# A change to a kernel

A Trainium2 kernel in Tile for eight cores. Each change is traced through the code before it is run; then its result is given, and at the end why.

## The inputs

From the reference program:

~~~python
kernel_name = 'mk_seq_postln_d1_jaxref_r4_19c1e3'
~~~

The reference program's inputs, by name, type and shape, before any split over the cores:

~~~text
L0_attn_x: bfloat16 [4, 1024, 512]
L0_attn_w_qkv: bfloat16 [512, 6144]
L0_attn_w_o: bfloat16 [2048, 512]
L0_ffn_router_w: bfloat16 [32, 512]
L0_ffn_e_bias: bfloat16 [32]
L0_ffn_W_gate: bfloat16 [32, 512, 256]
L0_ffn_W_up: bfloat16 [32, 512, 256]
L0_ffn_W_down: bfloat16 [32, 256, 512]
L0_ffn_shared_gate: bfloat16 [512, 512]
L0_ffn_shared_up: bfloat16 [512, 512]
L0_ffn_shared_down: bfloat16 [512, 512]
~~~

## The kernel

This version passes the check below. Parts that the changes do not touch are left out, as marked.

~~~python
import numpy as np
import ml_dtypes
import concourse.bass as bass
import concourse.tile as tile
from concourse import mybir
_N_CORES = 8
F32 = mybir.dt.float32
BF = mybir.dt.bfloat16
I32 = mybir.dt.int32
U32 = mybir.dt.uint32
ALU = mybir.AluOpType
ACT = mybir.ActivationFunctionType
AX = mybir.AxisListType
GROUPS = [list(range(8))]
ALL8 = ("core_a", "core_b", "hbm")
B, S, D = 4, 1024, 512
NH, DH = 16, 128
E, K, I = 32, 4, 256
CAP = 160
SCALE_QK = 1.0 / float(np.sqrt(np.float32(DH)))
def input_shard_spec():
    return {
        "L0_ffn_W_gate": (ALL8, None, None),
        "L0_ffn_W_up": (ALL8, None, None),
        "L0_ffn_W_down": (ALL8, None, None),
    }
def _consts():
# ... lines 28 to 31 left out
    c["upper"] = (t[:, None] <= t[None, :]).astype(np.float32).astype(bf)
    pb, pj, pr = t // 32, (t % 32) // 8, t % 8
    blk = pb * 8 + pr
    c["tri"] = ((pj[:, None] == pj[None, :]) & (blk[:, None] < blk[None, :])).astype(np.float32).astype(bf)
    sl = np.arange(640)
# ... lines 37 to 40 left out
    c["iota32"] = np.tile(np.arange(32, dtype=np.float32), (128, 1))
# ... lines 42 to 45 left out
    c["iota128"] = np.tile(np.arange(128, dtype=np.float32), (128, 1)).astype(bf)
    c["jrow"] = np.repeat((pj[:, None] == np.arange(4)[None, :]).astype(np.float32), 128, 1).astype(bf)
    c["pidx"] = np.arange(128, dtype=np.float32)[:, None]
    c["cbase"] = np.tile((e // 4 * 128).astype(np.float32), (128, 1))
# ... lines 50 to 66 left out
def _weave(main, *fills):
    for step, _ in enumerate(main):
        for start, per, g in fills:
            if step >= start:
                for _ in range(per):
                    next(g, None)
def _drain(*gens):
    live = list(gens)
    while live:
        for g in list(live):
            try:
                next(g)
            except StopIteration:
                live.remove(g)
def _seq(*parts):
    for p in parts:
        if callable(p):
            p = p()
        if p is not None and hasattr(p, "__next__"):
            yield from p
        else:
            yield
def _wait(n):
    for _ in range(n):
        yield
def kernel(tc: tile.TileContext, ins: dict, outs: list) -> None:
# ... lines 93 to 102 left out
    x1_dram = nc.dram_tensor("x1_all", [B * S, D], BF)
    y_dram = [nc.dram_tensor(f"y_all{i}", [E * CAP, D], BF) for i in range(3)]
    from contextlib import ExitStack
    with ExitStack() as st:
        cp = st.enter_context(tc.tile_pool(name="const", bufs=1))
        wp = st.enter_context(tc.tile_pool(name="wts", bufs=1))
        big = st.enter_context(tc.tile_pool(name="big", bufs=1))
        sm = st.enter_context(tc.tile_pool(name="small", bufs=2))
        keep = st.enter_context(tc.tile_pool(name="keep", bufs=1))
        psS = st.enter_context(tc.tile_pool(name="psS", bufs=2, space=bass.MemoryType.PSUM))
        psO = st.enter_context(tc.tile_pool(name="psO", bufs=1, space=bass.MemoryType.PSUM))
        psM = st.enter_context(tc.tile_pool(name="psM", bufs=2, space=bass.MemoryType.PSUM))
        def pipeline(slow):
            def cload(name, shape, dt, src=None):
                t = cp.tile(shape, dt, name="c_" + name)
                nc.sync.dma_start(out=t[:], in_=cd[name][:, :] if src is None else src)
                return t
            ident = cload("ident", [128, 128], BF)
            xn0 = big.tile([128, 8, D], BF, name="xn", tag="xn", bufs=2)
# ... lines 122 to 124 left out
            wq_sb = wp.tile([128, 4, 2, 256], BF, name="wq_sb")
# ... lines 126 to 128 left out
            xown = keep.tile([128, B, D], BF, name="xown")
            nc.scalar.dma_start(out=xown[:], in_=x[:, bass.ds(pid_act * 128, 128), :].rearrange("b p d -> p b d"))
            ones1 = cload("ones1", [128, 1], F32)
            wv_sb = big.tile([128, 4, 2048], BF, name="wv_sb", tag="wvx", bufs=1)
# ... lines 133 to 135 left out
            wo_sb = wp.tile([128, 16, D], BF, name="wo_sb")
# ... lines 137 to 139 left out
            rwn = big.tile([32, D], BF, name="rwn", tag="pr", bufs=8)
# ... lines 141 to 143 left out
            ebb = cp.tile([128, 32], BF, name="ebb")
            nc.sync.dma_start(out=ebb[:], in_=eb.rearrange("(o e) -> o e", o=1).broadcast_to([128, 32]))
            mhalf = cp.tile([128, 1], F32, name="mhalf")
# ... lines 147 to 160 left out
            rwT = wp.tile([128, 4, 32], BF, name="rwT")
            def load_router():
                ps = psM.tile([128, 4, 32], BF, name="pm")
                for c in range(4):
                    nc.tensor.transpose(ps[:, c, :], rwn[:, c * 128:(c + 1) * 128], ident[:32, :32])
                nc.vector.tensor_copy(rwT[:], ps[:])
            def load_T(w, name, dst):
                n = big.tile([128, 4, 512], BF, name="wnat", tag="xn", bufs=2)
                nc.sync.dma_start(out=n[:], in_=w.rearrange("(c p) d -> p c d", p=128))
                t = wp.tile([128, 4, 512], BF, name=name)
                dst.append(t)
                yield from _wait(6)
                for dk in range(4):
                    p = psM.tile([128, 512], BF, name="pm")
                    for ik in range(4):
                        nc.tensor.transpose(p[:, ik * 128:(ik + 1) * 128], n[:, ik, dk * 128:(dk + 1) * 128], ident[:])
                    nc.vector.tensor_copy(t[:, dk, :], p[:])
                    yield
            wd_sb = wp.tile([128, 4, 2, 512], BF, name="wd_sb")
            def load_experts():
                wgu = big.tile([128, 2, 4, 4, 256], BF, name="wgu", tag="wvx", bufs=1)
                wg_sb, wu_sb = wgu[:, 0], wgu[:, 1]
                for j in range(4):
                    nc.sync.dma_start(out=wg_sb[:, j], in_=wg[j].rearrange("(c p) i -> p c i", p=128))
                    nc.sync.dma_start(out=wu_sb[:, j], in_=wu[j].rearrange("(c p) i -> p c i", p=128))
                    nc.sync.dma_start(out=wd_sb[:, j], in_=wd[j].rearrange("(c p) d -> p c d", p=128))
                return wg_sb, wu_sb
            carry = [keep.tile([32, 1], F32, name=f"carry{b}") for b in range(B + 1)]
            nc.vector.memset(carry[0][:], 0.0)
            dtab = keep.tile([128, 128], BF, name="dtab")
            nc.vector.memset(dtab[:], 0.0)
            wts_k, row_k, x1s_k = [], [], []
            xTs = [big.tile([128, 8, 4, 128], BF, name="xT", bufs=2) for b in range(1)]
            def ev(i):
                return nc.vector.tensor_copy if i % 2 else nc.scalar.copy
            def transpose_x0():
                xT = xTs[0]
                for n in range(8):
                    p = psM.tile([128, 512], BF, name="pm")
                    for c in range(4):
                        nc.tensor.transpose(p[:, c * 128:(c + 1) * 128], xn0[:, n, c * 128:(c + 1) * 128], ident[:])
                    ev(n)(xT[:, n, :, :], p[:].rearrange("p (c t) -> p c t", c=4))
            xoT = keep.tile([128, B, 4, 128], BF, name="xoT")
            def transpose_own():
                for b in range(B):
                    p = psM.tile([128, 512], BF, name="pm")
                    for c in range(4):
                        nc.tensor.transpose(p[:, c * 128:(c + 1) * 128], xown[:, b, c * 128:(c + 1) * 128], ident[:])
                    nc.vector.tensor_copy(xoT[:, b, :, :], p[:].rearrange("p (c t) -> p c t", c=4))
            def gather_xT(b):
                xT = big.tile([128, 8, 4, 128], BF, name="xT", bufs=2)
                xTs.append(xT)
                with tc.collective(replica_groups=GROUPS, stream="x", shared_outs=[xT[:]], sems=1) as cc:
                    (s,) = cc.sems
                    inc = cc.remote_dma_broadcast_einops(xT[:], xoT[:, b], remote_sem=s, repeat="R p c f -> S p R c f")
                    cc.wait_inc(s, inc, acquire=[xT[:]])
            vT = big.tile([128, B, 2, 8, 128], F32, name="vT", bufs=1)
            def project_v():
                for c16 in range(16):
                    r, h = c16 // 2, c16 % 2
                    p = psM.tile([128, 512], F32, name="pm")
                    for c in range(4):
                        nc.tensor.matmul(p[:].rearrange("p (b t) -> p b t", b=B), wv_sb[:, c, c16 * 128:(c16 + 1) * 128],
                                         xoT[:, :, c, :], start=(c == 0), stop=(c == 3))
                    ev(c16)(vT[:, :, h, r, :], p[:].rearrange("p (b t) -> p b t", b=B))
                    yield
            qks = {}
            def project(b):
                xT = xTs[b]
                qks[b] = {}
                for h in range(2):
                    for s2 in (1, 0):
                        t = qks[b][h, s2] = big.tile([128, S], BF, name="qk", bufs=8)
                        for half in range(2):
                            p = psM.tile([128, 512], F32, name="pm")
# ... lines 236 to 243 left out
            def scores(b, h, qt):
                p = psS.tile([128, S], F32, name="S")
                for half in range(2):
                    nc.tensor.matmul(p[:, half * 512:(half + 1) * 512], qks[b][h, 0][:, qt * 128:(qt + 1) * 128],
                                     qks[b][h, 1][:, half * 512:(half + 1) * 512], start=True, stop=True)
                return p
            accs = []
            c4s, rsums = {}, {}
            def attend(b):
                c4 = c4s[b] = big.tile([128, 8, 4], BF, name="c4", bufs=2)
                rs = sm.tile([128, 2, 8], F32, name="rsum")
                rb = sm.tile([128, 2, 8], BF, name="rb")
                prs, cps = {}, {}
                def colsum(h, qt):
                    if qt == 0:
                        cps[h] = psO.tile([128, 8, 8], F32, name="cps")
                    for kt in range(8):
                        nc.tensor.matmul(cps[h][:, qt, kt:kt + 1], prs[h, qt][:, kt * 128:(kt + 1) * 128],
                                         rb[:, h, qt:qt + 1], start=True, stop=True)
                    if qt == 7:
                        cs = sm.tile([128, 8], F32, name="cs")
                        nc.vector.reduce_sum(cs[:], cps[h][:].rearrange("p q k -> p k q"), axis=AX.X)
                        nc.vector.tensor_copy(c4[:, :, h], cs[:])
                        nc.vector.tensor_tensor(c4[:, :, 2 + h], cs[:], c4[:, :, h], op=ALU.subtract)
                def recip(h, qt):
                    with nc.allow_low_precision(reason="the reciprocal row sums are matmul operands"):
                        nc.vector.reciprocal(rb[:, h, qt:qt + 1], rs[:, h, qt:qt + 1])
                steps = [(h, qt) for h in range(2) for qt in range(8)]
                LAG = 4
                for i, (h, qt) in enumerate(steps):
                    p = scores(b, h, qt)
                    pr = prs[h, qt] = big.tile([128, S], BF, name="pr", tag="pr", bufs=8)
                    if slow:
                        m = sm.tile([128, 1], F32, name="slow_m")
                        nc.vector.reduce_max(m[:], p[:], axis=AX.X)
                        nm = sm.tile([128, 1], F32, name="slow_nm")
                        nc.vector.tensor_scalar(nm[:], m[:], -SCALE_QK, None, op0=ALU.mult)
                        nc.scalar.activation(pr[:], p[:], ACT.Exp, bias=nm[:], scale=SCALE_QK, accum_out=rs[:, h, qt:qt + 1])
                    else:
                        nc.scalar.activation(pr[:], p[:], ACT.Exp, scale=SCALE_QK, accum_out=rs[:, h, qt:qt + 1])
                    if i >= LAG:
                        colsum(*steps[i - LAG])
                    if i >= 2:
                        recip(*steps[i - 2])
                    yield
                for i in range(LAG):
                    if i < 2:
                        recip(*steps[14 + i])
                    colsum(*steps[16 - LAG + i])
                rsums[b] = rs
            def count_safe(b):
                rs = rsums[b]
                ok = sm.tile([128, 16], F32, name="ok")
                ok2 = sm.tile([128, 16], F32, name="ok2")
                cnt = sm.tile([128, 1], F32, name="okc")
                rf = rs[:].rearrange("p h q -> p (h q)")
                nc.vector.tensor_scalar(ok[:], rf, float(2.0 ** -60), None, op0=ALU.is_ge)
                nc.vector.scalar_tensor_tensor(ok2[:], rf, float(2.0 ** 60), ok[:], op0=ALU.is_le, op1=ALU.mult,
                                               accum_out=cnt[:])
                acc = keep.tile([128, 4], F32, name=f"okacc{b}")
                if b == 0:
                    nc.vector.tensor_copy(acc[:], cnt[:].broadcast_to([128, 4]))
                else:
                    nc.vector.tensor_tensor(acc[:], accs[b - 1][:], cnt[:].broadcast_to([128, 4]), op=ALU.add)
                accs.append(acc)
            def exchange_c(b):
                c4 = c4s[b]
                p = psM.tile([4, 8, 128], BF, name="pm")
                for kt in range(8):
                    nc.tensor.transpose(p[:, kt, :], c4[:, kt, :], ident[:])
                cs = sm.tile([4, 8, 128], BF, name="csend", bufs=1)
                nc.vector.tensor_copy(cs[:, 0:4], p[:, 0:4])
                nc.scalar.copy(cs[:, 4:8], p[:, 4:8])
                crecv = sm.tile([4, 8, 128], BF, name="crecv")
                with tc.collective(replica_groups=GROUPS, stream="c", shared_outs=[crecv[:]], sems=1) as cc:
                    (s,) = cc.sems
                    inc = cc.remote_dma_broadcast_einops(crecv[:], cs[:], remote_sem=s, rearrange="R p S f -> S p R f")
                    cc.wait_inc(s, inc, acquire=[crecv[:]])
                crs[b] = crecv
            def exchange_flags():
                pf = psM.tile([4, 1], F32, name="pm")
                nc.tensor.matmul(pf[:], accs[3][:], ones1[:], start=True, stop=True)
                fs = sm.tile([4, 8, 8], BF, name="fsend", bufs=1)
                nc.vector.tensor_scalar(fs[:], pf[:].unsqueeze(2).broadcast_to([4, 8, 8]), 2048.0 * B - 0.5, None, op0=ALU.is_lt)
                frecv = sm.tile([4, 8, 8], BF, name="frecv", bufs=1)
                with tc.collective(replica_groups=GROUPS, stream="c", shared_outs=[frecv[:]], sems=1) as cc:
                    (s,) = cc.sems
                    inc = cc.remote_dma_broadcast_einops(frecv[:], fs[:], remote_sem=s, rearrange="R p S f -> S p R f")
                    cc.wait_inc(s, inc, acquire=[frecv[:]])
                return frecv
            def layernorm_stats(t):
                stt = sm.tile([128, 6], F32, name="bnst")
                nc.vector.bn_stats(stt[:], t)
                mv = sm.tile([128, 2], F32, name="bnmv")
                nc.vector.bn_aggr(mv[:], stt[:])
                ve = sm.tile([128, 1], F32, name="bnve")
                nc.vector.tensor_scalar(ve[:], mv[:, 1:2], 1e-5, None, op0=ALU.add)
                y = sm.tile([128, 1], F32, name="bny")
                sh = sm.tile([128, 1], I32, name="bnsh")
                nc.vector.tensor_scalar(sh[:], ve[:].bitcast(I32), 1, None, op0=ALU.logical_shift_right)
                nc.vector.tensor_scalar(y[:].bitcast(I32), sh[:], -1.0, float(0x5F3759DF), op0=ALU.mult, op1=ALU.add)
                for c in (3.0, 12.0, 768.0):
                    z = sm.tile([128, 1], F32, name="bnz")
                    nc.vector.scalar_tensor_tensor(z[:], y[:], ve[:], y[:], op0=ALU.mult, op1=ALU.mult)
                    y2 = sm.tile([128, 1], F32, name="bny")
                    nc.vector.scalar_tensor_tensor(y2[:], z[:], c, y[:], op0=ALU.subtract, op1=ALU.mult)
                    y = y2
                rs = sm.tile([128, 1], F32, name="bnrs")
                nc.vector.tensor_scalar(rs[:], y[:], -1.0 / 8192.0, None, op0=ALU.mult)
                return mv, rs
            def tokens(b):
                while b not in crs:
                    yield
                crecv = crs[b]
                vc = [big.tile([128, 8, 128], BF, name="vc", tag="pr", bufs=8) for _ in range(2)]
                pa = psO.tile([128, 512], F32, name="pa")
                for i in range(5):
                    if i < 4:
                        h, half = i // 2, i % 2
                        p = psM.tile([128, 4, 128], F32, name="pm")
                        nc.tensor.matmul(p[:], hsel[:, h, :], crecv[:, half * 4:(half + 1) * 4, :], start=True, stop=True)
                        nc.vector.tensor_tensor(vc[h][:, half * 4:(half + 1) * 4, :], p[:], vT[:, b, h, half * 4:(half + 1) * 4, :], op=ALU.mult)
                    if i >= 1:
                        h, half = (i - 1) // 2, (i - 1) % 2
                        for r in range(half * 4, half * 4 + 4):
                            nc.tensor.matmul(pa[:], vc[h][:, r, :], wo_sb[:, 2 * r + h, :],
                                             start=(i == 1 and r == 0), stop=(i == 4 and r == 7))
                    yield
                t = sm.tile([128, D], F32, name="tsum", bufs=1)
                nc.vector.tensor_tensor(t[:], pa[:], xown[:, b, :], op=ALU.add)
                mv, rs = layernorm_stats(t[:])
                nmr = sm.tile([128, 1], F32, name="x1nmr", bufs=1)
                nc.vector.scalar_tensor_tensor(nmr[:], mv[:, 0:1], -1.0, rs[:], op0=ALU.mult, op1=ALU.mult)
                x1h = sm.tile([128, D], BF, name="x1h")
                nc.scalar.activation(x1h[:], t[:], ACT.Identity, bias=nmr[:], scale=rs[:])
                x1 = keep.tile([128, D], F32, name=f"x1s{b}")
                nc.vector.tensor_scalar(x1[:], t[:], mv[:, 0:1], rs[:], op0=ALU.subtract, op1=ALU.mult)
                x1l = sm.tile([128, D], BF, name="x1l", bufs=1)
                nc.vector.tensor_tensor(x1l[:], x1[:], x1h[:], op=ALU.subtract)
                yield from _wait(lat["ln"])
                p = psM.tile([128, 8, 128], BF, name="pm")
                for c in range(4):
                    nc.tensor.transpose(p[:, c, :], x1h[:, c * 128:(c + 1) * 128], ident[:])
                for c in range(4):
                    nc.tensor.transpose(p[:, 4 + c, :], x1l[:, c * 128:(c + 1) * 128], ident[:])
                exchange_x1(b, dict(x1h=x1h))
                x1T = keep.tile([128, 4, 128], BF, name=f"x1T{b}")
                nc.vector.tensor_copy(x1T[:], p[:, 0:4, :])
                x1lT = sm.tile([128, 4, 128], BF, name="x1lT", bufs=1)
                nc.scalar.copy(x1lT[:], p[:, 4:8, :])
                yield from _wait(1)
                pl = psM.tile([128, 32], F32, name="pm")
                for c in range(8):
                    nc.tensor.matmul(pl[:], (x1T if c < 4 else x1lT)[:, c % 4, :], rwT[:, c % 4, :], start=(c == 0), stop=(c == 7))
                yield
                ex = sm.tile([128, 32], F32, name="r_ex")
                nc.scalar.activation(ex[:], pl[:], ACT.Exp, scale=-1.0)
                nc.vector.tensor_scalar(ex[:], ex[:], 1.0, None, op0=ALU.add)
                sc0 = sm.tile([128, 32], F32, name="r_sc0")
                nc.vector.reciprocal(sc0[:], ex[:])
                sc = sm.tile([128, 32], F32, name="r_sc")
                nc.vector.tensor_tensor(sc[:], sc0[:], ebb[:], op=ALU.add)
                v4 = sc[:].rearrange("p (g c) -> p g c", c=4)
                pr6 = sm.tile([128, 8, 6], F32, name="r_p6", bufs=1)
                nc.vector.tensor_tensor(pr6[:, :, 0:3], v4[:, :, 0:3], v4[:, :, 1:4], op=ALU.add)
                nc.vector.tensor_tensor(pr6[:, :, 3:5], v4[:, :, 0:2], v4[:, :, 2:4], op=ALU.add)
                nc.vector.tensor_tensor(pr6[:, :, 5], v4[:, :, 0], v4[:, :, 3], op=ALU.add)
                gs = sm.tile([128, 8], F32, name="r_gs")
                nc.vector.reduce_max(gs[:], pr6[:], axis=AX.X)
                yield
                g8 = sm.tile([128, 8], F32, name="r_g8")
                gi = sm.tile([128, 8], U32, name="r_gi")
                nc.vector.max(g8[:], gs[:])
                nc.vector.max_index(gi[:], g8[:], gs[:])
                g3 = sm.tile([128, 8, 3], F32, name="r_g3", bufs=1)
                nc.vector.tensor_tensor(g3[:], iota32[:, 0:8].unsqueeze(2).broadcast_to([128, 8, 3]),
                                        gi[:, 0:3].unsqueeze(1).broadcast_to([128, 8, 3]), op=ALU.is_equal)
                gm = sm.tile([128, 8], F32, name="r_gm")
                nc.vector.reduce_sum(gm[:], g3[:], axis=AX.X)
                mk = sm.tile([128, 32], F32, name="r_mk")
                nc.vector.tensor_tensor(mk[:].rearrange("p (g c) -> p g c", c=4), sc[:].rearrange("p (g c) -> p g c", c=4),
                                        gm[:].unsqueeze(2).broadcast_to([128, 8, 4]), op=ALU.mult)
                yield
                m8 = sm.tile([128, 8], F32, name="r_m8")
                mi = sm.tile([128, 8], U32, name="r_mi")
                nc.vector.max(m8[:], mk[:])
                nc.vector.max_index(mi[:], m8[:], mk[:])
                oh = keep.tile([128, 4, 32], BF, name=f"oh{b}")
                nc.vector.tensor_tensor(oh[:], iota32[:].unsqueeze(1).broadcast_to([128, 4, 32]),
                                        mi[:, 0:4].unsqueeze(2).broadcast_to([128, 4, 32]), op=ALU.is_equal)
                yield from _wait(lat["r"])
                pc = psM.tile([32, 128], F32, name="pm")
                for k in range(4):
                    nc.tensor.matmul(pc[:], oh[:, k, :], upper[:], start=(k == 0), stop=(k == 3))
                cT = sm.tile([32, 128], BF, name="cT")
                nc.vector.tensor_copy(cT[:], pc[:])
                tk = tks[b] = dict(x1h=x1h, cT=cT, oh=oh, x1s=x1, x1T=x1T)
                calls[b] = exchange_tok(b, tk)
                yield
                ei = keep.tile([128, 4], F32, name=f"ei{b}")
                nc.vector.tensor_copy(ei[:], mi[:, 0:4])
                tk["ei"] = ei
                ow = sm.tile([128, 4, 32], F32, name="r_ow", bufs=1)
                nc.vector.tensor_tensor(ow[:], oh[:], sc0[:].unsqueeze(1).broadcast_to([128, 4, 32]), op=ALU.mult)
                w4 = sm.tile([128, 4], F32, name="r_w4")
                nc.vector.reduce_sum(w4[:], ow[:], axis=AX.X)
                wsum = sm.tile([128, 1], F32, name="r_ws")
                nc.vector.reduce_sum(wsum[:], w4[:], axis=AX.X)
                nc.vector.tensor_scalar(wsum[:], wsum[:], 1e-20, None, op0=ALU.add)
                wr = sm.tile([128, 1], F32, name="r_wr")
                nc.vector.reciprocal(wr[:], wsum[:])
                wk = keep.tile([128, 4], F32, name=f"wk{b}")
                nc.vector.tensor_scalar(wk[:], w4[:], wr[:], 2.5, op0=ALU.mult, op1=ALU.mult)
                tk["wk"] = wk
                yield
            def shared(b):
                tk = tks[b]
                sgT, suT, sdT = shT
                x1T = tk["x1T"]
                h = big.tile([128, 4, 128], BF, name="sh_h", tag="pr", bufs=8)
                for ik in range(4):
                    pg = psM.tile([128, 2, 128], F32, name="pm")
                    for c in range(4):
                        nc.tensor.matmul(pg[:, 0, :], sgT[:, c, ik * 128:(ik + 1) * 128], x1T[:, c, :], start=(c == 0), stop=(c == 3))
                    for c in range(4):
                        nc.tensor.matmul(pg[:, 1, :], suT[:, c, ik * 128:(ik + 1) * 128], x1T[:, c, :], start=(c == 0), stop=(c == 3))
                    th = sm.tile([128, 128], F32, name="sh_th", bufs=1)
                    nc.scalar.activation(th[:], pg[:, 0, :], ACT.Tanh, scale=0.5)
                    tg = sm.tile([128, 128], F32, name="sh_tg", bufs=1)
                    nc.vector.scalar_tensor_tensor(tg[:], th[:], 1.0, pg[:, 0, :], op0=ALU.add, op1=ALU.mult)
                    nc.vector.scalar_tensor_tensor(h[:, ik, :], tg[:], 0.5, pg[:, 1, :], op0=ALU.mult, op1=ALU.mult)
                    yield
                yield
                pd = psM.tile([128, 512], F32, name="pm")
                for ik in range(4):
                    nc.tensor.matmul(pd[:], h[:, ik, :], sdT[:, ik, :], start=(ik == 0), stop=(ik == 3))
                nc.vector.tensor_tensor(tk["x1s"][:], pd[:], tk["x1s"][:], op=ALU.add)
                yield
            def exchange_tok(b, tk):
                call = big.tile([32, 8, 128], BF, name="call", bufs=2)
                with tc.collective(replica_groups=GROUPS, stream="t", shared_outs=[call[:]], sems=1) as cc:
                    (s,) = cc.sems
                    inc = cc.remote_dma_broadcast_einops(call[:], tk["cT"][:], remote_sem=s, repeat="R p f -> S p R f")
                    cc.wait_inc(s, inc, acquire=[call[:]])
                return call
            def exchange_x1(b, tk):
                xv = x1_dram[b * S:(b + 1) * S, :].rearrange("(r p) d -> p r d", p=128)
                with tc.collective(replica_groups=GROUPS, stream="v", shared_outs=[xv], sems=1) as cc:
                    (s,) = cc.sems
                    inc = cc.remote_dma_broadcast_einops(xv, tk["x1h"][:], remote_sem=s, repeat="R p f -> S p R f")
                    cc.wait_inc(s, inc, acquire=[xv])
            def positions(b):
                tk, call = tks[b], calls[b]
                p = psM.tile([128, 128], F32, name="pm")
                for r in range(8):
                    nc.tensor.matmul(p[32 * b:32 * b + 32, :], sel[:, r, :], call[:, r, :], start=(r == 0), stop=(r == 7),
                                     tile_position=(0, 32 * b))
                nc.vector.tensor_copy(dtab[32 * b:32 * b + 32, :], p[32 * b:32 * b + 32, :])
                placed.add(b)
            def rows(b):
                tk, call = tks[b], calls[b]
                cnt = call[:, :, 127]
                tmp = sm.tile([32, 8], F32, name="p_tmp")
                pf = sm.tile([32, 1], F32, name="p_pf")
                tot = sm.tile([32, 1], F32, name="p_tot")
# ... lines 509 to 514 left out
                dg = sm.tile([32, 32], BF, name="p_dg")
                nc.vector.tensor_scalar(dg[:], ident[:32, :32], pf[:], None, op0=ALU.mult)
                yield
                pp = psM.tile([128, 64], F32, name="pm")
# ... lines 519 to 522 left out
                if compact:
                    st = sm.tile([32, 1], F32, name="p_st", bufs=1)
                    nc.vector.tensor_scalar(st[:], carry[b][:], float(CAP), None, op0=ALU.min)
                    new = sm.tile([32, 1], BF, name="p_new", bufs=1)
                    nc.vector.scalar_tensor_tensor(new[:], carry[b + 1][:], float(CAP), st[:], op0=ALU.min, op1=ALU.subtract)
                    pb = psM.tile([32, 1], F32, name="pm")
                    nc.tensor.matmul(pb[:], slte[:], new[:], start=True, stop=True)
                    off = sm.tile([32, 1], F32, name="p_off", bufs=1)
                    nc.vector.tensor_tensor(off[:], pb[:], st[:], op=ALU.subtract)
                    ov = sm.tile([32, 1], F32, name="p_ov", bufs=1)
                    nc.vector.tensor_tensor(ov[:], pb[:], new[:], op=ALU.add)
                    ovb = sm.tile([32, 1], BF, name="p_ovb", bufs=1)
                    nc.vector.tensor_scalar(ovb[:], ov[:], 128.5, None, op0=ALU.is_gt)
                    dg2 = sm.tile([32, 32], BF, name="p_dg2", bufs=1)
                    nc.vector.tensor_scalar(dg2[:], ident[:32, :32], off[:], None, op0=ALU.mult)
                    nc.tensor.matmul(pp[:, 32:64], ones32[:], dg2[:], start=True, stop=True)
                    po = psM.tile([1, 1], F32, name="pm")
                    nc.tensor.matmul(po[:], ovb[:], ones32[:, 0:1], start=True, stop=True)
                    tk["over"] = sm.tile([1, 1], F32, name="p_over")
                    nc.vector.tensor_copy(tk["over"][:], po[:])
                pm = sm.tile([128, 4, 32], F32, name="p_pm", bufs=1)
                nc.vector.tensor_tensor(pm[:], tk["oh"][:], pp[:, 0:32].unsqueeze(1).broadcast_to([128, 4, 32]), op=ALU.mult)
                p4 = sm.tile([128, 4], F32, name="p_p4")
                nc.vector.reduce_sum(p4[:], pm[:], axis=AX.X)
                wv = keep.tile([128, 4], F32, name=f"wv{b}")
                nc.vector.scalar_tensor_tensor(wv[:], p4[:], float(CAP), tk["wk"][:], op0=ALU.is_le, op1=ALU.mult)
                rowf = sm.tile([128, 4], F32, name="p_rowf")
                if compact:
                    ob = sm.tile([128, 32], F32, name="p_ob", bufs=1)
# ... lines 552 to 558 left out
                row = keep.tile([128, 4], I32, name=f"row{b}")
# ... lines 560 to 563 left out
            def experts(batches, ydst):
# ... lines 565 to 567 left out
                pe = psM.tile([128, 1], F32, name="pm")
                nc.tensor.matmul(pe[:hi, :], tri[:hi, :hi], dtab[:hi, 127:128], start=True, stop=True)
                ex = sm.tile([128, 1], F32, name="e_ex")
                nc.vector.tensor_copy(ex[lo:hi], pe[lo:hi])
                en = sm.tile([128, 1], F32, name="e_en")
                nc.vector.tensor_tensor(en[lo:hi], ex[lo:hi], dtab[lo:hi, 127:128], op=ALU.add)
                dp = sm.tile([128, 129], BF, name="e_dp")
                nc.vector.tensor_scalar(dp[lo:hi, 0:128], dtab[lo:hi, :], ex[lo:hi], 200.0, op0=ALU.add, op1=ALU.min)
                nc.vector.tensor_copy(dp[lo:hi, 128:129], basec[lo:hi])
                ge = big.tile([128, 640], BF, name="e_ge", tag="pr", bufs=8)
                nc.vector.tensor_scalar(ge[lo:hi], stab[lo:hi], ex[lo:hi], None, op0=ALU.is_ge)
                ohs = big.tile([128, 640], BF, name="e_oh", tag="pr", bufs=8)
                nc.vector.scalar_tensor_tensor(ohs[lo:hi], stab[lo:hi], en[lo:hi], ge[lo:hi], op0=ALU.is_lt, op1=ALU.mult)
                yield
                idx = sm.tile([128, 5], I32, name="e_idx")
                xg = big.tile([128, 5, D], BF, name="xg", tag="xn", bufs=2)
                for i in range(5):
                    pg = psM.tile([128, 132], F32, name="pm")
                    nc.tensor.matmul(pg[:, 0:129], ohs[lo:hi, i * 128:(i + 1) * 128], dp[lo:hi, :], start=True, stop=True)
                    le = sm.tile([128, 128], F32, name="e_le", bufs=1)
                    ct = sm.tile([128, 1], F32, name="e_ct")
# ... lines 589 to 592 left out
                for i in range(5):
                    nc.gpsimd.indirect_dma_start(out=xg[:, i, :], out_offset=None, in_=x1_dram[:, :],
                                                 in_offset=bass.IndirectOffsetOnAxis(ap=idx[:, i:i + 1], axis=0))
                yield from _wait(lat["g"])
                xgT = big.tile([128, 4, 640], BF, name="xgT", tag="xn", bufs=2)
                for i in range(5):
                    yield
                    pt = psM.tile([128, 512], BF, name="pm")
# ... lines 601 to 603 left out
                for j in range(4):
                    yield
                    sl = slice(j * CAP, (j + 1) * CAP)
                    p = psS.tile([128, 2, 512], F32, name="S")
# ... lines 608 to 615 left out
                    th = big.tile([128, 2, CAP], F32, name="e_th", tag="pr", bufs=8)
                    nc.scalar.activation(th[:], pG, ACT.Tanh, scale=0.5)
                    tg = big.tile([128, 2, CAP], F32, name="e_tg", tag="pr", bufs=8)
                    nc.vector.scalar_tensor_tensor(tg[:], th[:], 1.0, pG, op0=ALU.add, op1=ALU.mult)
                    hh = big.tile([128, 2, CAP], BF, name="e_h", tag="pr", bufs=8)
                    nc.vector.scalar_tensor_tensor(hh[:], tg[:], 0.5, pU, op0=ALU.mult, op1=ALU.mult)
                    yield
                    ysb = big.tile([80, 2, D], BF, name="ysb", tag="qk", bufs=8)
                    for c in range(2):
                        py = psM.tile([80, D], F32, name="pm")
# ... lines 626 to 636 left out
            def experts_last(b, ydst):
# ... lines 638 to 640 left out
                pe = psM.tile([128, 1], F32, name="pm")
                nc.tensor.matmul(pe[:hi, :], tri[:hi, :hi], dtab[:hi, 127:128], start=True, stop=True)
                en = sm.tile([128, 1], F32, name="e_en")
                nc.vector.tensor_tensor(en[lo:hi], pe[lo:hi], dtab[lo:hi, 127:128], op=ALU.add)
                ex = sm.tile([128, 1], F32, name="e_ex")
                nc.vector.tensor_scalar(ex[lo:hi], pe[lo:hi], float(CAP), None, op0=ALU.min)
                ln = sm.tile([128, 1], BF, name="e_ln", bufs=1)
                nc.vector.scalar_tensor_tensor(ln[lo:hi], en[lo:hi], float(CAP), ex[lo:hi], op0=ALU.min, op1=ALU.subtract)
                pc = psM.tile([128, 1], F32, name="pm")
                nc.tensor.matmul(pc[:], slt[lo:hi, :], ln[lo:hi, :], start=True, stop=True)
                cs = sm.tile([128, 1], F32, name="e_cs", bufs=1)
                nc.vector.tensor_copy(cs[lo:hi], pc[lo:hi])
                ce = sm.tile([128, 1], F32, name="e_ce", bufs=1)
                nc.vector.tensor_tensor(ce[lo:hi], pc[lo:hi], ln[lo:hi], op=ALU.add)
                ge = sm.tile([128, 128], BF, name="e_ge1", bufs=1)
                nc.vector.tensor_scalar(ge[lo:hi], iota128[lo:hi], cs[lo:hi], None, op0=ALU.is_ge)
                oh = sm.tile([128, 128], BF, name="e_oh1", bufs=1)
                nc.vector.scalar_tensor_tensor(oh[lo:hi], iota128[lo:hi], ce[lo:hi], ge[lo:hi], op0=ALU.is_lt, op1=ALU.mult)
                dp = sm.tile([128, 129], BF, name="e_dp")
                nc.vector.tensor_scalar(dp[lo:hi, 0:128], dtab[lo:hi, :], cs[lo:hi], 255.0, op0=ALU.add, op1=ALU.min)
                nc.vector.tensor_copy(dp[lo:hi, 128:129], basec[lo:hi])
                pg = psM.tile([128, 132], F32, name="pm")
                nc.tensor.matmul(pg[:, 0:129], oh[lo:hi, :], dp[lo:hi, :], start=True, stop=True)
                le = sm.tile([128, 128], F32, name="e_le", bufs=1)
                ct = sm.tile([128, 1], F32, name="e_ct")
                nc.vector.tensor_scalar(le[:], pg[:, 0:128], pidx[:], None, op0=ALU.is_le, op1=ALU.add, accum_out=ct[:])
                idx = sm.tile([128, 1], I32, name="e_idx1", bufs=1)
                nc.vector.tensor_tensor(idx[:], ct[:], pg[:, 128:129], op=ALU.add)
                nc.vector.tensor_scalar(idx[:], idx[:], 0, B * S - 1, op0=ALU.max, op1=ALU.min)
                xg = big.tile([128, D], BF, name="xg1", tag="pr", bufs=8)
                nc.gpsimd.indirect_dma_start(out=xg[:], out_offset=None, in_=x1_dram[:, :],
                                             in_offset=bass.IndirectOffsetOnAxis(ap=idx[:, 0:1], axis=0))
                pk = psM.tile([128, 4, 128], F32, name="pm")
                for j in range(4):
                    nc.tensor.matmul(pk[:, j, :], jrow[lo:hi, j, :], oh[lo:hi, :], start=True, stop=True)
                mask = sm.tile([128, 4, 128], BF, name="e_mask", bufs=1)
                nc.scalar.copy(mask[:], pk[:])
                yield from _wait(lat["g"])
                pt = psM.tile([128, 512], BF, name="pm")
                for c in range(4):
                    nc.tensor.transpose(pt[:, c * 128:(c + 1) * 128], xg[:, c * 128:(c + 1) * 128], ident[:])
                xgT = big.tile([128, 4, 128], BF, name="xgT1", tag="pr", bufs=8)
                nc.vector.tensor_copy(xgT[:], pt[:].rearrange("p (c t) -> p c t", c=4))
                py = psO.tile([128, D], F32, name="cps")
                hs = []
                def down(j):
                    for it in range(2):
                        nc.tensor.matmul(py[:], hs[j][:, it, :], wd_sb[:, j, it, :], start=(j == 0 and it == 0), stop=(j == 3 and it == 1))
                for j in range(4):
                    p = psS.tile([128, 2, 4, 128], F32, name="S")
                    for u in range(2):
                        w = (wg_sb, wu_sb)[u]
                        for it in range(2):
                            for c in range(4):
                                nc.tensor.matmul(p[:, u, it, :], w[:, j, c, it * 128:(it + 1) * 128], xgT[:, c, :], start=(c == 0), stop=(c == 3))
                    if j > 0:
                        down(j - 1)
                    th = big.tile([128, 2, 128], F32, name="e_th", tag="pr", bufs=8)
                    nc.scalar.activation(th[:], p[:, 0, 0:2, :], ACT.Tanh, scale=0.5)
                    tg = big.tile([128, 2, 128], F32, name="e_tg", tag="pr", bufs=8)
                    nc.vector.scalar_tensor_tensor(tg[:], th[:], 1.0, p[:, 0, 0:2, :], op0=ALU.add, op1=ALU.mult)
                    nc.vector.scalar_tensor_tensor(tg[:], tg[:], 0.5, p[:, 1, 0:2, :], op0=ALU.mult, op1=ALU.mult)
                    hh = big.tile([128, 2, 128], BF, name="e_h", tag="pr", bufs=8)
                    nc.vector.tensor_tensor(hh[:], tg[:], mask[:, j, :].unsqueeze(1).broadcast_to([128, 2, 128]), op=ALU.mult)
                    hs.append(hh)
                    yield
                down(3)
                ysb = sm.tile([128, D], BF, name="ysb1", bufs=1)
                nc.vector.tensor_copy(ysb[:], py[:])
                yv = ydst[0:1024, :].rearrange("(r p) d -> p r d", r=8)
                with tc.collective(replica_groups=GROUPS, stream="y", shared_outs=[yv], sems=1) as cc:
                    (s,) = cc.sems
                    inc = cc.remote_dma_broadcast_einops(yv, ysb[:], remote_sem=s, repeat="R p f -> S p R f")
                    cc.wait_inc(s, inc, acquire=[yv])
                ready.add(id(ydst))
                yield
            def finish(b, ysrc):
                while id(ysrc) not in ready:
                    yield
                tk = tks[b]
                ygs = []
                for k in range(4):
                    yg = big.tile([128, D], BF, name="yg", tag="qk", bufs=8)
                    nc.gpsimd.indirect_dma_start(out=yg[:], out_offset=None, in_=ysrc[:, :],
                                                 in_offset=bass.IndirectOffsetOnAxis(ap=tk["row"][:, k:k + 1], axis=0))
                    ygs.append(yg)
                yield from _wait(lat["g"])
                pa = psM.tile([128, D], F32, name="pm")
                for k in range(4):
                    dw = sm.tile([128, 128], BF, name="dw", bufs=4)
                    nc.vector.tensor_scalar(dw[:], ident[:], tk["wv"][:, k:k + 1], None, op0=ALU.mult)
                    nc.tensor.matmul(pa[:], dw[:], ygs[k][:], start=(k == 0), stop=(k == 3))
                t2 = sm.tile([128, D], F32, name="tsum", bufs=1)
                nc.vector.tensor_tensor(t2[:], pa[:], tk["x1s"][:], op=ALU.add)
                mv, rs = layernorm_stats(t2[:])
                yield
                y = big.tile([128, D], BF, name="yfin", tag="pr", bufs=8)
                nc.vector.tensor_scalar(y[:], t2[:], mv[:, 0:1], rs[:], op0=ALU.subtract, op1=ALU.mult)
                every = big.tile([128, 8, D], BF, name="every", tag="xT", bufs=2)
                with tc.collective(replica_groups=GROUPS, stream="o", shared_outs=[every[:]], sems=1) as cc:
                    (s,) = cc.sems
                    inc = cc.remote_dma_broadcast_einops(every[:], y[:], remote_sem=s, repeat="R p f -> S p R f")
                    cc.wait_inc(s, inc, acquire=[every[:]])
                nc.sync.dma_start(out=out[b].rearrange("(r p) d -> p r d", p=128), in_=every[:])
            lat = dict(ln=6, g=5, r=2)
            tks, crs, calls, shT = {}, {}, {}, []
            placed, ready = set(), set()
            eng = {mybir.EngineType.PE, mybir.EngineType.Activation, mybir.EngineType.DVE, mybir.EngineType.Pool}
            def new_slots(b, ydst):
                return experts([b], ydst) if slow else experts_last(b, ydst)
            def adv(g, n=1):
                for _ in range(n):
                    next(g, None)
            with tc.manual_schedule(engines=eng):
                transpose_x0()
                p0 = project(0)
                adv(p0, 8)
                transpose_own()
                gather_xT(1)
                pv, p1 = project_v(), project(1)
                _weave(attend(0), (0, 2, p0), (4, 1, pv), (8, 1, pv), (8, 1, p1))
                _drain(pv, p1)
                exq = lambda b: _seq(_wait(1), lambda: exchange_c(b), lambda: count_safe(b))
                load_router()
                gather_xT(2)
                wg_sb, wu_sb = load_experts()
                p2, e0, t0 = project(2), exq(0), tokens(0)
                _weave(attend(1), (0, 1, p2), (0, 1, e0), (5, 2, t0))
                _drain(p2)
                gather_xT(3)
                p3, e1 = project(3), exq(1)
                lt = _seq(load_T(sg, "sgT", shT), load_T(su, "suT", shT), load_T(sd, "sdT", shT))
                s1 = _seq(lambda: positions(0), lambda: rows(0), tokens(1))
                _weave(attend(2), (0, 1, p3), (0, 1, e1), (0, 1, t0), (0, 1, lt), (4, 2, s1))
                _drain(p3, lt)
                e2, t2 = exq(2), tokens(2)
                full = _seq(s1, _wait(1), lambda: positions(1), lambda: experts([0, 1], y_dram[0]))
                sh0 = shared(0)
                _weave(attend(3), (0, 1, e2), (0, 1, full), (6, 2, t2), (6, 1, full), (14, 1, sh0))
                exchange_c(3)
                lat.update(ln=1, g=1, r=1)
                rest = _seq(lambda: positions(2), lambda: new_slots(2, y_dram[1]), lambda: rows(2))
                chain = _seq(tokens(3), lambda: positions(3), lambda: new_slots(3, y_dram[2]))
                sh1, sh2, sh3, r1 = shared(1), shared(2), shared(3), rows(1)
                f0, f1, f2, f3 = [finish(b, y_dram[max(0, b - 1)]) for b in range(B)]
                if slow:
                    _drain(full)
                    _drain(t2)
                    _drain(r1)
                    _drain(rest)
                    _drain(chain)
                    _drain(sh0)
                    _drain(sh1)
                    count_safe(3)
                    frecv = exchange_flags()
                else:
                    for g, n in ((t2, 30), (full, 6), (rest, 2), (full, 6), (chain, 5), (full, 30), (chain, 1),
                                 (rest, 2), (chain, 1), (rest, 1), (chain, 1), (rest, 1), (chain, 1), (rest, 1), (chain, 1), (sh0, 2), (chain, 1),
                                 (sh0, 4), (chain, 1), (r1, 5), (f0, 1), (rest, 2), (sh1, 2), (chain, 2),
                                 (f0, 1), (sh1, 2), (chain, 1), (f0, 1), (f1, 1), (sh1, 2), (f2, 1), (chain, 1), (f1, 1), (chain, 1), (f1, 1), (chain, 3), (sh2, 4), (rows(3), 5)):
                        if n:
                            adv(g, n)
                        else:
                            g()
                    count_safe(3)
                    frecv = exchange_flags()
                    _drain(full, chain, rest, sh0, sh1)
                _drain(f0)
                _drain(f1)
                _drain(sh2)
                _drain(f2)
                if slow:
                    _drain(rows(3))
                _drain(sh3)
                _drain(f3)
                fl = sm.tile([1, 1], F32, name="fl")
                nc.vector.reduce_sum(fl[:], frecv[0:1, :, 0], axis=AX.X)
                for b in range(2, B):
                    if "over" in tks[b]:
                        nc.vector.tensor_tensor(fl[:], fl[:], tks[b]["over"][:], op=ALU.add)
                flag = sm.tile([1, 1], I32, name="flag")
                nc.vector.tensor_copy(flag[:], fl[:])
            return flag
        flag = pipeline(False)
        unsafe = nc.values_load(flag[0:1, 0:1], min_val=0, max_val=128)
        with tc.If(unsafe > 0):
            pipeline(True)
~~~

## The check

Each version is built for the chip and then run in the instruction-level simulator with its race detector on. The run must end, and the outputs must be finite and agree with the reference within bounds. A version can fail by a data race, a semaphore race, a deadlock, NaN or inf, wrong values, a read of memory that it has not written, or a refusal by the build. The simulator fills memory that was never written with NaN and refuses most reads of bytes that still belong to an earlier tile. Tile gives a tile its slot at its first write; tiles of one tag take their slots in the order in which the code first writes them, while other ready work may be reordered; a deadlock over slots is found when the kernel is built.

## Change 1, to the kernel above

~~~diff
--- before.py
+++ after.py
@@ -332,23 +332,25 @@
                     cc.wait_inc(s, inc, acquire=[frecv[:]])
                 return frecv
             def layernorm_stats(t):
-                stt = sm.tile([128, 6], F32, name="bnst")
+                stt = sm.tile([128, 6], F32, name="bnst", bufs=4)
                 nc.vector.bn_stats(stt[:], t)
-                mv = sm.tile([128, 2], F32, name="bnmv")
+                mv = sm.tile([128, 2], F32, name="bnmv", bufs=4)
                 nc.vector.bn_aggr(mv[:], stt[:])
-                ve = sm.tile([128, 1], F32, name="bnve")
+                ve = sm.tile([128, 1], F32, name="bnve", bufs=4)
                 nc.vector.tensor_scalar(ve[:], mv[:, 1:2], 1e-5, None, op0=ALU.add)
-                y = sm.tile([128, 1], F32, name="bny")
-                sh = sm.tile([128, 1], I32, name="bnsh")
+                y = sm.tile([128, 1], F32, name="bny", bufs=4)
+                sh = sm.tile([128, 1], I32, name="bnsh", bufs=4)
                 nc.vector.tensor_scalar(sh[:], ve[:].bitcast(I32), 1, None, op0=ALU.logical_shift_right)
                 nc.vector.tensor_scalar(y[:].bitcast(I32), sh[:], -1.0, float(0x5F3759DF), op0=ALU.mult, op1=ALU.add)
                 for c in (3.0, 12.0, 768.0):
-                    z = sm.tile([128, 1], F32, name="bnz")
+                    z = sm.tile([128, 1], F32, name="bnz", bufs=4)
                     nc.vector.scalar_tensor_tensor(z[:], y[:], ve[:], y[:], op0=ALU.mult, op1=ALU.mult)
-                    y2 = sm.tile([128, 1], F32, name="bny")
+                    y2 = sm.tile([128, 1], F32, name="bny", bufs=4)
                     nc.vector.scalar_tensor_tensor(y2[:], z[:], c, y[:], op0=ALU.subtract, op1=ALU.mult)
                     y = y2
-                rs = sm.tile([128, 1], F32, name="bnrs")
+                    if c < 700.0:
+                        yield
+                rs = sm.tile([128, 1], F32, name="bnrs", bufs=4)
                 nc.vector.tensor_scalar(rs[:], y[:], -1.0 / 8192.0, None, op0=ALU.mult)
                 return mv, rs
             def tokens(b):
@@ -371,7 +373,8 @@
                     yield
                 t = sm.tile([128, D], F32, name="tsum", bufs=1)
                 nc.vector.tensor_tensor(t[:], pa[:], xown[:, b, :], op=ALU.add)
-                mv, rs = layernorm_stats(t[:])
+                mv, rs = yield from layernorm_stats(t[:])
+                yield from _wait(lat["ln"])
                 nmr = sm.tile([128, 1], F32, name="x1nmr", bufs=1)
                 nc.vector.scalar_tensor_tensor(nmr[:], mv[:, 0:1], -1.0, rs[:], op0=ALU.mult, op1=ALU.mult)
                 x1h = sm.tile([128, D], BF, name="x1h")
@@ -380,7 +383,7 @@
                 nc.vector.tensor_scalar(x1[:], t[:], mv[:, 0:1], rs[:], op0=ALU.subtract, op1=ALU.mult)
                 x1l = sm.tile([128, D], BF, name="x1l", bufs=1)
                 nc.vector.tensor_tensor(x1l[:], x1[:], x1h[:], op=ALU.subtract)
-                yield from _wait(lat["ln"])
+                yield from _wait(lat["l2"])
                 p = psM.tile([128, 8, 128], BF, name="pm")
                 for c in range(4):
                     nc.tensor.transpose(p[:, c, :], x1h[:, c * 128:(c + 1) * 128], ident[:])
@@ -730,9 +733,9 @@
                     dw = sm.tile([128, 128], BF, name="dw", bufs=4)
                     nc.vector.tensor_scalar(dw[:], ident[:], tk["wv"][:, k:k + 1], None, op0=ALU.mult)
                     nc.tensor.matmul(pa[:], dw[:], ygs[k][:], start=(k == 0), stop=(k == 3))
-                t2 = sm.tile([128, D], F32, name="tsum", bufs=1)
+                t2 = big.tile([128, D], F32, name="tsum2", tag="pr", bufs=8)
                 nc.vector.tensor_tensor(t2[:], pa[:], tk["x1s"][:], op=ALU.add)
-                mv, rs = layernorm_stats(t2[:])
+                mv, rs = yield from layernorm_stats(t2[:])
                 yield
                 y = big.tile([128, D], BF, name="yfin", tag="pr", bufs=8)
                 nc.vector.tensor_scalar(y[:], t2[:], mv[:, 0:1], rs[:], op0=ALU.subtract, op1=ALU.mult)
@@ -742,7 +745,7 @@
                     inc = cc.remote_dma_broadcast_einops(every[:], y[:], remote_sem=s, repeat="R p f -> S p R f")
                     cc.wait_inc(s, inc, acquire=[every[:]])
                 nc.sync.dma_start(out=out[b].rearrange("(r p) d -> p r d", p=128), in_=every[:])
-            lat = dict(ln=6, g=5, r=2)
+            lat = dict(ln=2, l2=3, g=5, r=2)
             tks, crs, calls, shT = {}, {}, {}, []
             placed, ready = set(), set()
             eng = {mybir.EngineType.PE, mybir.EngineType.Activation, mybir.EngineType.DVE, mybir.EngineType.Pool}
@@ -778,7 +781,7 @@
                 sh0 = shared(0)
                 _weave(attend(3), (0, 1, e2), (0, 1, full), (6, 2, t2), (6, 1, full), (14, 1, sh0))
                 exchange_c(3)
-                lat.update(ln=1, g=1, r=1)
+                lat.update(ln=1, l2=1, g=1, r=1)
                 rest = _seq(lambda: positions(2), lambda: new_slots(2, y_dram[1]), lambda: rows(2))
                 chain = _seq(tokens(3), lambda: positions(3), lambda: new_slots(3, y_dram[2]))
                 sh1, sh2, sh3, r1 = shared(1), shared(2), shared(3), rows(1)
@@ -794,8 +797,8 @@
                     count_safe(3)
                     frecv = exchange_flags()
                 else:
-                    for g, n in ((t2, 30), (full, 6), (rest, 2), (full, 6), (chain, 5), (full, 30), (chain, 1),
-                                 (rest, 2), (chain, 1), (rest, 1), (chain, 1), (rest, 1), (chain, 1), (rest, 1), (chain, 1), (sh0, 2), (chain, 1),
+                    for g, n in ((t2, 30), (full, 6), (rest, 2), (full, 6), (chain, 5), (full, 30), (chain, 3),
+                                 (rest, 2), (chain, 2), (rest, 1), (chain, 1), (rest, 1), (chain, 1), (rest, 1), (chain, 1), (sh0, 2), (chain, 1),
                                  (sh0, 4), (chain, 1), (r1, 5), (f0, 1), (rest, 2), (sh1, 2), (chain, 2),
                                  (f0, 1), (sh1, 2), (chain, 1), (f0, 1), (f1, 1), (sh1, 2), (f2, 1), (chain, 1), (f1, 1), (chain, 1), (f1, 1), (chain, 3), (sh2, 4), (rows(3), 5)):
                         if n:
~~~

### Trace

1. The hunks in order.
 - `layernorm_stats`: `bnst`, `bnmv`, `bnve`, `bny`, `bnsh`, `bnz`, `bnrs` go from two slots (the pool default) to `bufs=4`. The function becomes a generator with `if c < 700.0: yield`.
 - `tokens`: `mv, rs = yield from layernorm_stats(t[:])`, then a wait of `lat["ln"]`; the wait before the transposes becomes `lat["l2"]`.
 - `finish`: `t2` leaves `tsum` (one slot, pool `sm`) for tag `pr` (eight slots, pool `big`), and uses `yield from`.
 - `lat`: `ln=2, l2=3`, later `ln=1, l2=1`.
 - Tail list: `(chain, 1)` becomes `(chain, 3)`, and the next one `(chain, 2)`.

2. Is every caller adapted to a generator? The two calls are in `tokens` and `finish`. Both now say `yield from`, and both are generators. `c` takes 3.0, 12.0, 768.0, so yields come after the first two only. `return mv, rs` reaches the caller as the value of `yield from`. Both `bny` calls give `bufs=4`, so one tag does not get two counts. `l2` is in the dict before any `tokens` body runs. This closes.

3. Does `tokens(0)` still deliver in time? Early yields: loop 5, statistics 2, `ln` 2, `l2` 3, `_wait(1)` 1, after `pl`, `gs` and `mk` 3, `r` 2, after `calls[b]` 1, last 1: 20, against 19 before. In `attend(1)`, `(5, 2, t0)` gives steps 5 to 15, 11 × 2 = 22 advances. `e0` sets `crs[0]` at step 1, so none is spent spinning. The generator ends at advance 21, and `positions(0)` in `attend(2)` finds `tks[0]` and `calls[0]`.

4. Does `s1` slip? `(4, 2, s1)` gives 24 advances: one for `positions(0)`, R for `rows(0)`, 20 for `tokens(1)`. R is partly in left-out lines; at least one yield is printed. Any remainder is run first by `full = _seq(s1, ...)`, which reaches `positions(1)` only after `tokens(1)` is exhausted. Correctness of values therefore does not depend on R.

5. Does `t2` slip into trouble? `(6, 2, t2)` gives steps 6 to 15, 20 advances, ending exactly at the twentieth yield, after `tk["wk"] = wk`. `(t2, 30)` then exhausts it before `rest` begins `positions(2)`. `tsum` keeps its single slot for `tokens` only. The last readers of `tokens(1)`'s `t` come in the middle of that generator, long before `tokens(2)` writes its own `t` near step 8; `tokens(3)` starts after `(t2, 30)`. No two `tokens` sums are needed at once.

6. The tail with `chain`. Late yields of `tokens(3)`: loop 5, statistics 2, `ln` 1, `l2` 1, `_wait(1)` 1, then 11 `pl`, 12 `gs`, 13 `mk`, 14 `r`, 15 `calls`, 16 last. `(chain, 5)` ends the loop; `(chain, 3)` ends at the `ln` yield, with the statistics complete; `(chain, 2)` runs the normalisation, then the transposes and `exchange_x1`. Five single advances before `(r1, 5)` end at 15. `(chain, 2)` then gives 16 and `positions(3)`. The three added yields match the three added advances, so everything later in `chain` keeps its old place.

7. The tail with `finish`. The body now takes five advances instead of three: gathers; `pa`, `t2` and first iteration; second iteration; third and `rs`; `y` and `every`. The list gives `f0` three, so `f0` stops with `t2`, `mv`, `ve` and one `y` alive. `f1` also gets three and stops likewise. `_drain(f0)` and `_drain(f1)` finish them later. The `f0` output collective therefore moves behind `exchange_flags()` and `_drain(full, chain, rest, sh0, sh1)`. The same generators run on all eight cores, and nothing before it reads `every`.

8. Could two half-done layernorms starve the small tags? At the pause `f0` holds one `bny`, one `bnve`, one `bnmv`. `f1` needs at most two `bny` together (`y` and `y2`), so three of four. On resuming, `f0` needs a second while `f1` holds one: three again. `bnve` and `bnmv` reach two of four. Slots come from a free pool, so a held slot does not block a free neighbour. `bnrs` is not written before the pause. `f2` in the list has only issued its gathers. With the old `bufs=2` this would have been a cycle; `bufs=4` closes it.

9. Does `pr` run out, now that `t2` stays through other work? Bytes first: `t2` is 512 × 4 = 2048 per partition, equal to `pr`'s 1024 × 2. Live slots: at `f0`'s second advance `sh_h` of `sh1` is live; `chain` advance 18 adds `xg1`. `sh1`'s sixth advance issues the `pd` matmuls, the last readers of its `sh_h`. Advance 19 (j = 0) holds `f0`'s `t2`, `xg1`, `xgT`, `th`, `tg`, `hh`: six at most. Then `f1`'s `t2` comes. Advance 20 (j = 1) holds two `t2`, `xgT`, old `hh`, `th`, `tg`, new `hh`: seven, even counting the old `hh` whose reader `down(0)` is issued first. The last expert steps are the same, and only after them does `(sh2, 4)` take one `sh_h`. `_drain(f0)` adds one `yfin`. Eight are never exceeded. `rest` had finished `experts_last` after 2+2+1+1+1 = 7 advances, before this.

10. `pr` during attention: the change lies after the `vc` loop, so `vc` keeps its steps, and `shared` is untouched. A later start of `full` by one advance would happen only if R exceeded three. Even then `ge` and `ohs` would be written near steps 3 and 4, before `t2` starts at step 6.

11. Other tags and data. `yg` in `qk`: `f0`'s four are read by its `pa` matmuls before `f1` gathers; `f1` and `f2` then hold eight of eight, and `f1`'s next advance contains its own readers. This order did not move. `pa` in `psM` is read by the `t2` add in the same advance, so no bank is held over a yield. `x1s[1]` is updated by `sh1`'s sixth advance, before `f1` reads it. `f2` reads `x1s[2]` after `_drain(sh2)`.

12. The slow path drains generators whole, one after another, so it holds fewer tiles than the list. New operands are float32 SBUF tiles read by VectorE; the only PSUM input in `t2`'s add is `pa`, and the Trainium skill (PSUM) allows VectorE one PSUM tensor input. The added small slots are a few hundred bytes even with padding.

13. Weighing. No step ended in a fault. The riskiest new access is `t2` of `f0` in `pr`, kept across `chain`'s expert steps and `f1`; the count of seven of eight closes it, and `bufs=4` closes the paused `y`. The remaining doubt is slot handling in left-out lines of `rows` and `experts`. The forecast is that the version runs to its end with matching values.

Verdict before the run: it passes the check (chance of passing: 86 in 100).

### Result

The version passed the check.

## Why change 1 passed

A near version deadlocked:

~~~text
concourse.bass_interp.DeadlockException: Deadlock detected!
Tile tsum_3144 (needed by I-3145, InstTensorTensor from kernel.py::737) is waiting for a slot of tag 'tsum' (without tag= or offset=, a tile's tag is its name) of pool 'small' (bufs=1); all of that tag's slots are held by tsum_2973.
If the tiles on a line above must be live at the same time, raise bufs= for their tag or give some of them another tag.
Core 0, ins I-3147, InstBNStats from kernel.py::336 deadlocked waiting for instruction I-3145, InstTensorTensor from kernel.py::737 to complete in instruction I-3147
[cut]
~~~

From that version to this one:

~~~diff
--- before.py
+++ after.py
@@ -333,23 +333,23 @@
                 return frecv
             def layernorm_stats(t):
-                stt = sm.tile([128, 6], F32, name="bnst")
+                stt = sm.tile([128, 6], F32, name="bnst", bufs=4)
                 nc.vector.bn_stats(stt[:], t)
-                mv = sm.tile([128, 2], F32, name="bnmv")
+                mv = sm.tile([128, 2], F32, name="bnmv", bufs=4)
                 nc.vector.bn_aggr(mv[:], stt[:])
-                ve = sm.tile([128, 1], F32, name="bnve")
+                ve = sm.tile([128, 1], F32, name="bnve", bufs=4)
                 nc.vector.tensor_scalar(ve[:], mv[:, 1:2], 1e-5, None, op0=ALU.add)
-                y = sm.tile([128, 1], F32, name="bny")
-                sh = sm.tile([128, 1], I32, name="bnsh")
+                y = sm.tile([128, 1], F32, name="bny", bufs=4)
+                sh = sm.tile([128, 1], I32, name="bnsh", bufs=4)
                 nc.vector.tensor_scalar(sh[:], ve[:].bitcast(I32), 1, None, op0=ALU.logical_shift_right)
                 nc.vector.tensor_scalar(y[:].bitcast(I32), sh[:], -1.0, float(0x5F3759DF), op0=ALU.mult, op1=ALU.add)
                 for c in (3.0, 12.0, 768.0):
-                    z = sm.tile([128, 1], F32, name="bnz")
+                    z = sm.tile([128, 1], F32, name="bnz", bufs=4)
                     nc.vector.scalar_tensor_tensor(z[:], y[:], ve[:], y[:], op0=ALU.mult, op1=ALU.mult)
-                    y2 = sm.tile([128, 1], F32, name="bny")
+                    y2 = sm.tile([128, 1], F32, name="bny", bufs=4)
                     nc.vector.scalar_tensor_tensor(y2[:], z[:], c, y[:], op0=ALU.subtract, op1=ALU.mult)
                     y = y2
                     if c < 700.0:
                         yield
-                rs = sm.tile([128, 1], F32, name="bnrs")
+                rs = sm.tile([128, 1], F32, name="bnrs", bufs=4)
                 nc.vector.tensor_scalar(rs[:], y[:], -1.0 / 8192.0, None, op0=ALU.mult)
                 return mv, rs
@@ -734,5 +734,5 @@
                     nc.vector.tensor_scalar(dw[:], ident[:], tk["wv"][:, k:k + 1], None, op0=ALU.mult)
                     nc.tensor.matmul(pa[:], dw[:], ygs[k][:], start=(k == 0), stop=(k == 3))
-                t2 = sm.tile([128, D], F32, name="tsum", bufs=1)
+                t2 = big.tile([128, D], F32, name="tsum2", tag="pr", bufs=8)
                 nc.vector.tensor_tensor(t2[:], pa[:], tk["x1s"][:], op=ALU.add)
                 mv, rs = yield from layernorm_stats(t2[:])
~~~

The easiest break is two layernorms half done at once. `layernorm_stats` now yields twice, so `finish` takes five advances, while the list gives `f0` and `f1` three each. `f0` therefore pauses with its `t2` still to be read by `nc.vector.tensor_scalar(y[:], t2[:], ...)`, which is issued only in `_drain(f0)`, after `f1`'s `t2` add in the scheduled order.

The deciding rule comes from the message: a tile waits while all slots of its tag are held. In the near version `t2` was `tsum` with `bufs=1`. `tsum_3144`, written by the InstTensorTensor I-3145, waited for `tsum_2973`, and BNStats I-3147 waited for I-3145. `tsum_2973` is likely `f0`'s `t2`; the message does not name its generator.

`big.tile([128, D], F32, name="tsum2", tag="pr", bufs=8)` removes that wait. At the heaviest chain step `pr` holds two `t2`, `xgT1`, two `hh`, `th` and `tg`: seven of eight.

`bufs=4` covers the next shortage. Paused `f0` keeps one `bny`, and `f1` needs two for `y` and `y2`, three in all. By that count two slots would also cycle; with `tsum` alone cured, not run.

On a chip. No chip run of this version is shown, and a pass in the simulator leaves that open.

The trace in hindsight. The forecast was right. Steps 7, 8 and 9 decided it: the three advances of `f0` and `f1`, three `bny` of four, seven `pr` of eight. Recounted, these hold, as do 20 against 19 yields in step 3 and 10 + 5 chain advances in step 6. Step 8's cycle at the old `bufs=2` is sound by count but is not the one the near run reported, which was `tsum`. Steps 4 and 10 left the yields of `rows` open as R, partly left out; the pass shows that their real number does no harm in this simulated run. It likewise settles step 13's doubt about slots in `rows` and `experts`.

To carry over. When a helper gains yields and two callers can stand paused in it, count for each tag the tiles that the paused callers hold plus those the running one needs, and compare with `bufs`.
